# A change to a kernel

A Trainium2 kernel in Tile. Each change is traced through the code before it is run; then its result is given, and at the end why.

## The inputs

From the reference program:

~~~python
kernel_name = 'mk_adj_preln_d2_adj_512_4bbcff'
def setup_inputs(seed: int = 0):
    np.random.seed(seed)
    _w = jnp.asarray
    def _rec_inputs():
        import jax
        import jax.numpy as jnp
        _gk = jax.random.key(seed)
        x = -0.0003929 + 0.9999 * jax.random.normal(jax.random.fold_in(_gk, 1), (128, 128, 512), jnp.float32)
        _w = (1.0 + jnp.arange(128, dtype=jnp.float32)) ** -0.5
        _w = _w / _w.mean()
        _pij = jnp.clip(0.0625 * _w[:, None] * _w[None, :], 0.0, 1.0)
        _a = jax.random.uniform(jax.random.fold_in(_gk, 2), (128, 128)) < _pij
        _a = jnp.logical_or(_a, jnp.eye(128, dtype=bool))
        _af = _a.astype(jnp.float32)
        _af = _af * jax.random.uniform(jax.random.fold_in(_gk, 3), (128, 128), jnp.float32, 0.05, 1)
        adj = _af
        return x, adj
    x, adj = _rec_inputs()
    def _L0_gnn_setup():
        import jax, jax.numpy as jnp
        import numpy as np
        B, N, D, O = (8, 4096, 512, 512)
        key = jax.random.key(seed)
        k1, k2, k3, k4 = jax.random.split(key, 4)
        x = jax.random.normal(k1, (B, N, D), dtype=jnp.float32)
        adj = jax.random.uniform(k2, (N, N), dtype=jnp.float32)
        weight = jax.random.normal(k3, (D, O), dtype=jnp.float32) * 0.02
        bias = jax.random.normal(k4, (O,), dtype=jnp.float32) * 0.02
        return {'x': x, 'adj': adj, 'weight': weight, 'bias': bias}
    _L0_gnn_all = _L0_gnn_setup()
    _L0_gnn_in = {k: v for k, v in _L0_gnn_all.items() if k in ('weight', 'bias', )}
    del _L0_gnn_all
    def _L1_gnn_setup():
        import jax, jax.numpy as jnp
        import numpy as np
        B, N, D, H = (16, 1025, 512, 8)
        LN_EPS = 1e-05
        def _make_mask(key, n):
            n_proto = n - 1
            adj = jax.random.bernoulli(key, 0.03, (n_proto, n_proto)).astype(jnp.float32)
            adj = jnp.clip(adj + adj.T + jnp.eye(n_proto, dtype=jnp.float32), 0.0, 1.0)
            mask = jnp.zeros((n, n), dtype=jnp.float32)
            mask = mask.at[0, :].set(1.0).at[:, 0].set(1.0)
            mask = mask.at[1:, 1:].set(adj)
            return mask
        key = jax.random.key(seed)
        ks = jax.random.split(key, 7)
        s = 1.0 / np.sqrt(D)
        return {'x': jax.random.normal(ks[0], (B, N, D), dtype=jnp.float32), 'w_qkv': jax.random.uniform(ks[1], (D, 3 * D), dtype=jnp.float32, minval=-s, maxval=s), 'w_proj': jax.random.uniform(ks[2], (D, D), dtype=jnp.float32, minval=-s, maxval=s), 'b_proj': jnp.zeros((D,), dtype=jnp.float32), 'ln_gamma': jnp.ones((D,), dtype=jnp.float32), 'ln_beta': jnp.zeros((D,), dtype=jnp.float32), 'attn_mask': _make_mask(ks[3], N)}
    _L1_gnn_all = _L1_gnn_setup()
    _L1_gnn_in = {k: v for k, v in _L1_gnn_all.items() if k in ('w_qkv', 'w_proj', 'b_proj', 'ln_gamma', 'ln_beta', )}
    del _L1_gnn_all
    return {
        "x": x,
        "adj": adj,
        "L0_gnn_weight": _L0_gnn_in["weight"],
        "L0_gnn_bias": _L0_gnn_in["bias"],
        "L1_gnn_w_qkv": _L1_gnn_in["w_qkv"],
        "L1_gnn_w_proj": _L1_gnn_in["w_proj"],
        "L1_gnn_b_proj": _L1_gnn_in["b_proj"],
        "L1_gnn_ln_gamma": _L1_gnn_in["ln_gamma"],
        "L1_gnn_ln_beta": _L1_gnn_in["ln_beta"],
    }
~~~

## The kernel

This version passes the check below.

~~~python
import heapq
from contextlib import ExitStack
import concourse.bass as bass
import concourse.tile as tile
from concourse import mybir
from concourse.masks import make_identity
from concourse._compat import with_exitstack
F32 = mybir.dt.float32
AF = mybir.ActivationFunctionType
ALU = mybir.AluOpType
AX = mybir.AxisListType
P = 128
EPS = 1e-5
MASKED = 1e30
@with_exitstack
def kernel_body(
    ctx: ExitStack,
    tc: tile.TileContext,
    x: bass.AP,
    adj: bass.AP,
    w0: bass.AP,
    b0: bass.AP,
    w_qkv: bass.AP,
    w_proj: bass.AP,
    b_proj: bass.AP,
    gamma: bass.AP,
    beta: bass.AP,
    out: bass.AP,
):
    nc = tc.nc
    B, N, D = x.shape
    H = 8
    HD = D // H
    C = D // P
    G = 4
    Q, R = 4, 32
    F = D // 2
    assert N == P and HD * 2 == P and B % G == 0
    scale = HD ** -0.5
    const = ctx.enter_context(tc.tile_pool(name="const", bufs=1))
    work = ctx.enter_context(tc.tile_pool(name="work", bufs=2))
    stat = ctx.enter_context(tc.tile_pool(name="stat", bufs=8))
    dram = ctx.enter_context(tc.tile_pool(name="dram", bufs=3, space=bass.MemoryType.DRAM))
    psum = ctx.enter_context(tc.tile_pool(name="psum", bufs=1, space=bass.MemoryType.PSUM))
    ctx.enter_context(tc.manual_schedule())
    LATER = []
    X, H0, YT, X1, X1D, H1, H1T, WQ, QKT, V, S, PT, OT, O, X1B, LEFT0, LEFT1, LEFT2 = ({} for _ in range(18))
    def load(i):
        X[i] = work.tile([P, D], F32, name="x", bufs=6)
        nc.sync.dma_start(out=X[i], in_=x[i])
    for i in range(2):
        load(i)
    adj_sb = const.tile([P, P], F32)
    nc.scalar.dma_start(out=adj_sb, in_=adj)
    w0_sb = const.tile([P, 7, 2, F], F32)
    wp_sb = const.tile([P, 7, 2, F], F32)
    b0_b = const.tile([P, D], F32)
    bp_b = const.tile([P, D], F32)
    gamma_b = const.tile([P, D], F32)
    beta_b = const.tile([P, D], F32)
    def block(w, row, col):
        return w[row * F:(row + 1) * F, col:col + F].rearrange("(c p) o -> p c o", p=P)
    BLOCKS = (0, 4), (5, 3)
    def load_square(w_sb, w, engs):
        for row, places in enumerate(BLOCKS):
            for col, k in enumerate(places):
                engs[row].dma_start(out=w_sb[:, k], in_=block(w, row, col * F))
    def broadcast(eng, t, src):
        eng.dma_start(out=t, in_=src.partition_broadcast(P))
    def combine(eng, b11, b12, b21, b22, t1, t2, t3, t4):
        eng.tensor_tensor(t1, b12, b11, op=ALU.subtract)
        eng.tensor_tensor(t2, b22, t1, op=ALU.subtract)
        eng.tensor_tensor(t3, b22, b12, op=ALU.subtract)
        eng.tensor_tensor(t4, b21, t2, op=ALU.subtract)
    def combine_square(eng, w):
        combine(eng, w[:, 0], w[:, 4], w[:, 5], w[:, 3], w[:, 1], w[:, 2], w[:, 4], w[:, 6])
    load_square(w0_sb, w0, (nc.scalar, nc.sync))
    for i in range(2, 4):
        load(i)
    broadcast(nc.sync, b0_b, b0)
    KINDS = range(3)
    def qkv_block(kind, row, col):
        return block(w_qkv, row, 2 * D + col * F if kind == 2 else col * D + kind * F)
    SUMS = {(kind, k): dram.tile([P, 2, F], F32, name=f"wt{kind}{k}", bufs=1) for kind in KINDS for k in (1, 2, 4, 6)}
    def load_qkv(kind, *names):
        pieces = []
        for name, bufs, shape in names:
            t = work.tile(shape, F32, name=name, bufs=bufs)
            t = t if len(shape) == 2 else t.rearrange("p a b -> p (a b)") if len(shape) == 3 else \
                t.rearrange("p a b c -> p (a b c)")
            pieces += [t[:, n:n + D].rearrange("p (c o) -> p c o", c=2) for n in range(0, t.shape[1], D)]
        for n in range(4):
            nc.sync.dma_start(out=pieces[n], in_=qkv_block(kind, n // 2, n % 2))
        for k, n in enumerate((0, 4, 5, 3, 6, 2, 7)):
            WQ[0, kind, k] = pieces[n]
        return pieces
    def combine_qkv(eng, t, kind, pieces):
        bs, ts = pieces[:4], pieces[4:8]
        for n, (k, first, second) in enumerate(((1, 1, 0), (2, 3, None), (4, 3, 1), (6, 2, None))):
            second = bs[second] if second is not None else ts[n // 2]
            put(t + 1.5 * n, combine_one, eng, SUMS[kind, k], ts[n], bs[first], second)
    def combine_one(eng, d, t, a, b):
        eng.tensor_tensor(t, a, b, op=ALU.subtract)
        nc.sync.dma_start(out=d, in_=t)
    def fetch(g, kind, k):
        t = WQ[g, kind, k] = work.tile([P, 2, F], F32, name="wq", bufs=5)
        plain = {0: (0, 0), 3: (1, 1), 5: (1, 0)}
        nc.sync.dma_start(out=t, in_=qkv_block(kind, *plain[k]) if k in plain else SUMS[kind, k])
    ident = const.tile([P, P], F32)
    make_identity(nc, ident)
    minus_half = const.tile([P, 2], F32)
    nc.vector.memset(minus_half, -0.5)
    adjT = const.tile([P, P], F32)
    maskb = const.tile([P, P], F32)
    def turn_adj():
        def idle(n):
            p = psum.tile([P, P], F32, tag="c0", name="pidle", bufs=1)
            for _ in range(n):
                nc.tensor.matmul(p, lhsT=ident, rhs=ident, start=True, stop=True)
        idle(5)
        pa = psum.tile([P, P], F32, tag="at", name="pa", bufs=4)
        nc.tensor.transpose(pa, adj_sb, ident)
        nc.scalar.copy(adjT, pa)
        idle(8)
    def make_mask():
        edge = const.tile([P, P], F32)
        some = const.tile([P, 1], F32)
        nc.vector.tensor_scalar(edge, adj_sb, 0.0, None, op0=ALU.not_equal)
        nc.vector.tensor_reduce(some, edge, AX.X, ALU.max)
        nc.vector.reciprocal(some, some)
        nc.vector.tensor_scalar(some, some, 0.0, None, op0=ALU.mult)
        nc.vector.tensor_scalar(edge, edge, 1.0, MASKED, op0=ALU.subtract, op1=ALU.mult)
        nc.vector.tensor_scalar(maskb, edge, some, None, op0=ALU.add)
    def stats_of(srcs):
        w = len(srcs)
        mv = stat.tile([P, 2, nc.vector.BN_AGGR_DIM], F32, name="mv")[:, :w]
        for n, src in enumerate(srcs):
            st = stat.tile([P, nc.vector.BN_STATS_DIM], F32, name="st")
            nc.vector.bn_stats(st, src)
            nc.vector.bn_aggr(mv[:, n], st)
        ve = stat.tile([P, 2], F32, name="ve")[:, :w]
        nc.vector.tensor_scalar(ve, mv[:, :, 1], EPS, None, op0=ALU.add)
        rs = stat.tile([P, 2], F32, name="rs")[:, :w]
        nc.gpsimd.tensor_tensor(rs, ve, minus_half[:, :w], op=ALU.pow)
        shift = stat.tile([P, 2], F32, name="shift")[:, :w]
        def shifts():
            nc.vector.scalar_tensor_tensor(shift, mv[:, :, 0], -1.0, rs, op0=ALU.mult, op1=ALU.mult)
        return shifts, [dict(bias=shift[:, n:n + 1], scale=rs[:, n:n + 1]) for n in range(w)]
    def exchange(t, dst, src):
        w = src.shape[2]
        d = dram.tile([P, Q, w], F32, name=f"d{w}")
        nc.sync.dma_start(out=d, in_=src)
        put(t, exchange_back, dst, d)
    def exchange_back(dst, d):
        for q in range(Q):
            nc.sync.dma_start(out=dst[q * R:(q + 1) * R, :, :],
                              in_=d[:, q, :].rearrange("(n r) w -> r n w", n=Q))
    def left_factors(t, gap, a11, a12, a21, a22, name):
        s1, s2, s3, s4 = (work.tile(list(a11.shape), F32, name=f"{name}{k}", bufs=1) for k in range(4))
        def combine(k, *a):
            put(t + k * gap, lambda: nc.gpsimd.tensor_tensor(*a[:3], op=a[3]))
        combine(0, s1, a21, a22, ALU.add)
        combine(1, s2, s1, a11, ALU.subtract)
        combine(2, s4, a12, s2, ALU.subtract)
        combine(3, s3, a11, a21, ALU.subtract)
        return a11, s1, s2, s4, s3, a12, a22
    PLAN = (("x", "start", 0), ("y", "start", 3), ("x", "start", 1), ("y", "add", 1), ("x", "add", 3),
            ("z", "add", 0), ("x", "start", 2))
    def seven(tags, product, start, results, after):
        banks = {}
        for k, (b, how, n) in enumerate(PLAN):
            t = yield
            first = k in (0, 1, 5)
            if first:
                banks[b] = psum.tile([P, 2, F], F32, tag=tags[b], name="pz" if b == "z" else f"p{tags[b]}",
                                      bufs=4 if b == "z" else 1)
            product(k, banks[b], first, k in (3, 5, 6))
            if how == "start":
                put(t + after[k], start, n, banks[b])
            else:
                put(t + after[k], add, results[n], banks[b])
    def add(c, p):
        nc.vector.tensor_tensor(c, p.rearrange("p a f -> p (a f)")[:, :c.shape[1]] if len(c.shape) == 2 else p, c,
                                op=ALU.add)
    def norm0(j, t):
        pair = 2 * j, 2 * j + 1
        shifts, args = stats_of([X[i] for i in pair])
        put(t + 3, shifts)
        def relu(i, arg):
            h0 = H0[i] = work.tile([P, D], F32, name="h0", bufs=2)
            nc.scalar.activation(h0, X[i], AF.Relu, **arg)
        def bias(x_):
            nc.gpsimd.tensor_tensor(x_, x_, b0_b, op=ALU.add)
        for i, arg in zip(pair, args):
            put(h0_at(i), relu, i, arg)
            put(h0_at(i) + (6 if i < AHEAD else 2), bias, X[i])
    def mix(i, t):
        p = psum.tile([P, C, P], F32, tag="at", name="pmix", bufs=4)
        for c in range(C):
            nc.tensor.matmul(p[:, c, :], lhsT=H0[i][:, c * P:(c + 1) * P], rhs=adjT, start=True, stop=True)
        del H0[i]
        if i % 2 == 0:
            YT[i // 2] = work.tile([P, C, 2, P], F32, name="yT")
        put(t + 1, nc.scalar.copy, YT[i // 2][:, :, i % 2, :], p)
    def pair_left(j, t, gap, src, left, name):
        y = src.pop(j)
        left[j] = left_factors(t, gap, y[:, 0:2, 0, :], y[:, 2:4, 0, :], y[:, 0:2, 1, :], y[:, 2:4, 1, :], name)
    def pair_chain(left, w_sb, tiles, addend, x, y):
        def product(k, p, first, last):
            for c in range(2):
                nc.tensor.matmul(p[:, 0, :], lhsT=left[k][:, c, :], rhs=w_sb[:, k, c, :], start=first and c == 0,
                                 stop=last and c == 1, skip_group_check=True)
        results = [t[:, n * F:(n + 1) * F] for t in tiles for n in range(2)]
        def start(n, p):
            nc.vector.tensor_tensor(results[n], p[:, 0, :], addend[n // 2][:, n % 2 * F:(n % 2 + 1) * F], op=ALU.add)
        return seven({"x": x, "y": y, "z": "at"}, product, start, results, [1.0] * 7)
    def layer0_whole(i, t):
        p = whole(YT, i, lambda row, col: w0_sb[:, BLOCKS[row][col]])
        X1[i] = work.tile([P, D], F32, name="x1", bufs=4)
        put(t + 3.6, nc.vector.tensor_tensor, X1[i], p, X.pop(i), ALU.add)
    def layer0(j):
        for b in (2 * j, 2 * j + 1):
            X1[b] = work.tile([P, D], F32, name="x1", bufs=4)
        return pair_chain(LEFT0.pop(j), w0_sb, (X1[2 * j], X1[2 * j + 1]), (X.pop(2 * j), X.pop(2 * j + 1)),
                          "d0", "d1")
    def norm1(j, t):
        pair = 2 * j, 2 * j + 1
        shifts, args = stats_of([X1[i] for i in pair])
        put(t + 3, shifts)
        for n, (i, arg) in enumerate(zip(pair, args)):
            put(t + 3 + n, norm1_out, i, t + 3 + n, arg)
    def norm1_out(i, t, arg):
        h1 = work.tile([P, Q, C, R], F32, name="h1")
        nc.scalar.activation(h1.rearrange("p q c r -> p c q r"), X1[i].rearrange("p (c q r) -> p c q r", c=C, q=Q),
                             AF.Relu, **arg)
        H1[i] = work.tile([P, Q, C * R], F32, name="h1x")
        exchange(t + 4.5, H1[i], h1.rearrange("p q c r -> p q (c r)"))
        put(t + (1.5 if i >= AHEAD else 0), keep_x1, i)
    def keep_x1(i):
        if i >= AHEAD:
            nc.gpsimd.tensor_tensor(X1[i], X1[i], beta_b, op=ALU.add)
        X1D[i] = dram.tile([P, D], F32, name="x1d", bufs=20)
        nc.sync.dma_start(out=X1D[i], in_=X1.pop(i))
    def flip(i):
        g, j = divmod(i, G)
        if j == 0:
            H1T[g] = work.tile([P, C, G, P], F32, name="h1T")
        nc.vector.transpose(H1T[g][:, :, j, :].rearrange("p c (q r) -> p q c r", q=Q),
                            H1.pop(i).rearrange("p q (c r) -> p q c r", c=C))
    def group_left(g, t, gap):
        h = H1T.pop(g)
        LEFT1[g] = left_factors(t, gap, h[:, 0:2, 0:2, :], h[:, 2:4, 0:2, :], h[:, 0:2, 2:4, :], h[:, 2:4, 2:4, :], "hsum")
    def qkv(g, kind):
        if kind == 0:
            QKT[g] = [work.tile([P, 2 * C, 2, P], F32, name="qkT", bufs=3) for _ in range(2)]
        if kind == 2:
            V[g] = [work.tile([P, 2, D], F32, name="v", bufs=3) for _ in range(2)]
            results = [t[:, :, n * F:(n + 1) * F] for t in V[g] for n in range(2)]
        else:
            results = [t[:, n * C + 2 * kind:n * C + 2 * kind + 2].rearrange("p m b n -> p m (b n)")
                       for t in QKT[g] for n in range(2)]
        def product(k, p, first, last):
            left, w = LEFT1[g][k], WQ.pop((g, kind, k))
            for half in range(2):
                for c in range(2):
                    if kind == 2:
                        lhsT, rhs = left[:, c, half, :], w[:, c, :]
                    else:
                        lhsT, rhs = w[:, c, half * P:(half + 1) * P], left[:, c].rearrange("p b n -> p (b n)")
                    nc.tensor.matmul(p[:, half, :], lhsT=lhsT, rhs=rhs, start=first and half == 0 and c == 0,
                                     stop=last and c == 1, skip_group_check=True)
        def start(n, p):
            nc.scalar.copy(results[n], p)
        odd = (3 * g + kind) % 2
        after = [1.9] * 7
        if kind == 2:
            after[1] = 6.2
        return seven({"x": f"c{odd}", "y": f"c{1 - odd}", "z": "at"}, product, start, results, after)
    def scores(i, t):
        g, j = divmod(i, G)
        qk = QKT[g][j // 2]
        ps = [psum.tile([P, C, P], F32, tag="at", name=f"ps{e}", bufs=4) for e in range(2)]
        for c in range(C):
            for e in range(2):
                r = slice(e * HD, (e + 1) * HD)
                nc.tensor.matmul(ps[e][:, c, :], lhsT=qk[r, c, j % 2, :], rhs=qk[r, C + c, j % 2, :],
                                 start=True, stop=True)
        put(t + 1, softmax_mask, i, ps)
    def softmax_mask(i, ps):
        s = work.tile([P, 2 * C, P], F32, name="s", bufs=2)
        m4 = maskb.unsqueeze(1).to_broadcast([P, C, P])
        for e in range(2):
            nc.vector.tensor_tensor(s[:, e * C:(e + 1) * C, :], ps[e], m4, op=ALU.add)
        put(softmax_at(i), softmax_max, i, softmax_at(i), s)
    def softmax_max(i, t, s):
        mx = stat.tile([P, H], F32, name="mx")
        nc.vector.tensor_reduce(mx, s, AX.X, ALU.max)
        nc.vector.tensor_scalar(mx, mx, -scale, None, op0=ALU.mult)
        put(t + 1.4, softmax_exp, i, t + 1.4, s, mx)
    def spare(i):
        return i > LATE and i % 2
    def late(n):
        if not LATER:
            t = work.tile([P, C, G, P], F32, name="h1T").rearrange("p (n c) j m -> p n (c j m)", n=2)
            LATER.extend(t[:, n].rearrange("p (q w) -> p q w", q=Q) for n in range(2))
        return LATER[n]
    def softmax_exp(i, t, s, shift):
        e = late(0) if spare(i) else work.tile([P, Q, H * R], F32, name="e", bufs=1)
        e = e.rearrange("p q (h r) -> p q h r", h=H)
        sm = stat.tile([P, H], F32, name="sm")
        def exps(heads):
            for h in heads:
                nc.scalar.activation(e[:, :, h, :], s[:, h, :].rearrange("p (q r) -> p q r", q=Q), AF.Exp,
                                     bias=shift[:, h:h + 1], scale=scale, accum_out=sm[:, h:h + 1])
        exps(range(H // 2))
        put(t + 2, exps, range(H // 2, H))
        put(t + 4.2, softmax_divide, i, t + 4.2, e, sm)
    def softmax_divide(i, t, e, sm):
        nc.vector.reciprocal(sm, sm)
        nc.gpsimd.tensor_tensor(e, e, sm.unsqueeze(1).unsqueeze(3).to_broadcast([P, Q, H, R]), op=ALU.mult)
        S[i] = late(1) if spare(i) else work.tile([P, Q, H * R], F32, name="sx", bufs=1)
        exchange(max(t + 5, read_at(i)), S[i], e.rearrange("p q h r -> p q (h r)"))
    def flip_probs(i):
        PT[i] = work.tile([P, 2 * C, P], F32, name="pT", bufs=2)
        nc.vector.transpose(PT[i].rearrange("p h (q r) -> p q h r", q=Q),
                            S.pop(i).rearrange("p q (h r) -> p q h r", h=H))
    def attend(i, t):
        v = V[i // G][i % G // 2][:, i % 2, :]
        p = psum.tile([P, C, P], F32, tag="at", name="po", bufs=4)
        for c in range(C):
            for e in range(2):
                h = (2 * c + e) * HD
                nc.tensor.matmul(p[e * HD:(e + 1) * HD, c, :], lhsT=v[:, h:h + HD],
                                 rhs=PT[i][:, e * C + c, :], start=True, stop=True)
        del PT[i]
        if i % 2 == 0:
            OT[i // 2] = work.tile([P, C, 2, P], F32, name="oT")
        put(t + 1.2, nc.scalar.copy, OT[i // 2][:, :, i % 2, :], p)
    def project(j):
        for b in (2 * j, 2 * j + 1):
            O[b] = work.tile([P, D], F32, name="o", bufs=4)
        return pair_chain(LEFT2.pop(j), wp_sb, (O[2 * j], O[2 * j + 1]), (bp_b, bp_b), "d1", "d0")
    def whole(src, i, rhs):
        p = psum.tile([P, 2, F], F32, tag=f"d{i % 2}", name=f"pd{i % 2}", bufs=1)
        y = src[i // 2] if i % 2 == 0 else src.pop(i // 2)
        for c in range(C):
            for col in range(2):
                nc.tensor.matmul(p[:, col, :], lhsT=y[:, c, i % 2, :], rhs=rhs(c // 2, col)[:, c % 2, :],
                                 start=c == 0 and col == 0, stop=c == C - 1, skip_group_check=True)
        return p.rearrange("p a f -> p (a f)")
    def project_whole(i, t):
        p = whole(OT, i, lambda row, col: wp_b12 if (row, col) == (0, 1) else wp_sb[:, BLOCKS[row][col]])
        O[i] = work.tile([P, D], F32, name="o", bufs=4)
        put(t + 3.6, nc.vector.tensor_tensor, O[i], p, bp_b, ALU.add)
    def reload(i):
        X1B[i] = work.tile([P, D], F32, name="x", bufs=6) if i >= LATE else work.tile([P, D], F32, name="x1b", bufs=2)
        nc.sync.dma_start(out=X1B[i], in_=X1D.pop(i))
    def finish(batches, t):
        shifts, args = stats_of([O[i] for i in batches])
        put(t + 3, shifts)
        for n, (i, arg) in enumerate(zip(batches, args)):
            put(t + 1 + 3 * n, lambda i=i: nc.gpsimd.tensor_tensor(X1B[i], X1B[i], O[i], op=ALU.add))
            put(t + 3 + 3 * n, finish_out, i, t + 3 + 3 * n, arg)
    def finish_out(i, t, arg):
        n = work.tile([P, D], F32, name="t", bufs=2)
        nc.scalar.activation(n, O.pop(i), AF.Identity, **arg)
        put(t + 1.5, lambda: nc.gpsimd.tensor_tensor(n, n, gamma_b, op=ALU.mult))
        put(t + 3, finish_last, i, n, X1B.pop(i))
    def finish_last(i, n, x1):
        if i < AHEAD:
            nc.gpsimd.tensor_tensor(n, n, beta_b, op=ALU.add)
        nc.gpsimd.tensor_tensor(n, n, x1, op=ALU.add)
        nc.sync.dma_start(out=out[i], in_=n)
    SLOT, SHORT, STEP = 17.8, 9.6, 4.3
    BEGIN, LAST, AHEAD = -3, B - G, 8
    START = BEGIN * SHORT - 38.5
    later, count = [], [0]
    def put(t, f, *a):
        count[0] += 1
        heapq.heappush(later, (t, count[0], f, a))
    def when(i, us):
        return i * SLOT + us if i >= 0 else i * SHORT + us * SHORT / SLOT
    def mix_at(i):
        return START + i * STEP if i < AHEAD else when(i - 10, (11.6, 9.2)[i % 2])
    def h0_at(i):
        if i < AHEAD:
            return mix_at(i) - (4.6 if i else 1.2)
        return when(i - 11 - i % 2, 13.2 if i % 2 else 12)
    def run(make, times):
        c = []
        def step(t, k):
            if k == 0:
                c.append(make())
                next(c[0])
            try:
                c[0].send(t)
            except StopIteration:
                pass
        for k, t in enumerate(times):
            put(t, step, t, k)
    LATE = LAST - G
    AT = {key: [] for key in "asQpD"}
    t, last = when(LATE, 0), ""
    for key in ("aassQQpQpQpQpQppQp" "aassQQpQpQpQpQppQpQQQQQ" "aassQpQppQp" "aassppQp" "QpQppQpppp"
                "aaD" "aaDDD"):
        AT[key].append(t)
        t += dict(a=0.9, s=0.9, Q=1.73, p=0.87, D=3.46)[key]
        t += 0.2 * (key != last and "a" in (key, last) or key != last and "s" in (key, last))
        last = key
    TAIL = when(LATE, 0)
    def scores_at(i):
        return when(i - i % 2, 2 + i % 2) if i < LATE else AT["s"][i - LATE]
    def softmax_at(i):
        if i < LATE:
            return when(i, 0.5) if i % 2 else scores_at(i) + 3
        return TAIL + (5, 13, 26, 35, 58, 63.5, 70.5, 76)[i - LATE]
    def read_at(i):
        if i < LATE:
            return when(i + 1, 9) if i % 2 else 0
        return TAIL + (16, 24, 37, 46, 69, 74.5, 81.5, 87)[i - LATE]
    def flip_at(i):
        if i < LATE:
            return when(i + 1, 15) if i % 2 else when(i + 2, 7.4)
        return TAIL + (27, 29.5, 56, 58, 73, 78.5, 89.3, 91)[i - LATE]
    def attend_at(i):
        return when(i - i % 2 + 4, i % 2) if i < LATE - 4 else AT["a"][i - LATE + 4]
    PAIR = ((5.6, 8.2, 10.8, 12.5, 15.0, 15.9, 18.5), (3.2, 5.8, 8.4, 10.1, 12.7, 13.5, 16.1))
    GROUP = (3.9, 6.5, 9.05, 13.3, 16.75), (1.5, 4.1, 6.7, 11.0, 14.4)
    for i in range(B):
        if i >= 4:
            put(START - 3 + i if i < 6 else mix_at(i - 6) + 10 if i < AHEAD else when(max(i - 13, (i - 16) / 2), 0), load, i)
        put(mix_at(i), mix, i, mix_at(i))
        put(scores_at(i), scores, i, scores_at(i))
        put(flip_at(i), flip_probs, i)
        put(attend_at(i), attend, i, attend_at(i))
    for j in range(B // 2):
        a, b = 2 * j, 2 * j + 1
        i = a - 8
        if a < AHEAD:
            t = mix_at(a) - (8.5 if a else 5)
            put(t, norm0, j, t)
            for n in (a, b):
                t = mix_at(n) + 5.2
                put(t, layer0_whole, n, t)
            t += 4.4
            flips = (t + 11.7, t + 12.7) if a < G else (t + 16, t + 17)
        else:
            t = when(i - 3, 5.2)
            put(t, norm0, j, t)
            t = when(i - 1, 12)
            put(t, pair_left, j, t, 2.5, YT, LEFT0, "ysum")
            run(lambda j=j: layer0(j), [when(i, p) for p in PAIR[0]])
            t = when(i, PAIR[0][6]) + 1.5
            flips = when(i + 2, 7.5), when(i + 2, 9)
        put(t, norm1, j, t)
        put(flips[0], flip, a)
        put(flips[1], flip, b)
        i = a + 5
        t = attend_at(b) + 2
        if b < LAST:
            put(t, pair_left, j, t, 3.4 if i < LATE else 1.5, OT, LEFT2, "osum")
            n = 7 * (a - LATE + 4) // 2
            times = [when(i, p) for p in PAIR[1]] if i < LATE else AT["p"][n:n + 7]
            run(lambda j=j: project(j), times)
            ends = [((a, b), when(i + 1, 1.2) if i < LATE else times[6] + 2.2)]
        else:
            ends = []
            for n in (a, b):
                t = AT["D"][n - LAST]
                put(t, project_whole, n, t)
                ends.append(((n,), t + 4.6))
        for batches, t in ends:
            for n in batches:
                put(t - 7 + 3 * (n % 2), reload, n)
            put(t, finish, batches, t)
    steps = []
    for g in range(B // G):
        i = g * G - 3
        t, gap = (START + 36.2, 1.4) if g == 0 else (when(i - 1, 13), 4) if i < LATE else (TAIL + 9.8, 2.2)
        put(t, group_left, g, t, gap)
        times = sorted(when(i + n, p) for n in range(G) for p in GROUP[(i + n) % 2] + ((13.1,) if n == 0 else ()))
        if i + G > LATE:
            n = sum(t < TAIL for t in times)
            times[n:] = AT["Q"][:5] if g == LATE // G else AT["Q"][5:]
        for kind in KINDS:
            run(lambda g=g, kind=kind: qkv(g, kind), times[7 * kind:7 * kind + 7])
        steps += [(t, g, n // 7, n % 7) for n, t in enumerate(times)]
    for n, (t, *a) in enumerate(steps):
        if a[0]:
            put(steps[n - 4][0] + 0.1, fetch, *a)
    put(START - 6, turn_adj)
    put(when(-2, 2), make_mask)
    for kind, (t, tiles) in enumerate((
            (START + 25, (("sx", 1, [P, Q, H * R]), ("pT", 2, [P, 2 * C, P]), ("s", 2, [P, 2 * C, P]), ("e", 1, [P, Q, H * R]))),
            (START + 37, (("pT", 2, [P, 2 * C, P]), ("s", 2, [P, 2 * C, P])) + (("o", 4, [P, D]),) * 4),
            (START + 48, (("oT", 2, [P, C, 2, P]),) * 2 + (("x1b", 2, [P, D]),) * 2 + (("t", 2, [P, D]),) * 2))):
        put(t - 12, lambda kind=kind, t=t, tiles=tiles: combine_qkv(nc.vector, t, kind, load_qkv(kind, *tiles)))
    put(when(-2, 9), combine_square, nc.gpsimd, w0_sb)
    put(START + 8, broadcast, nc.sync, beta_b, beta)
    put(when(0, 12), load_square, wp_sb, w_proj, (nc.sync, nc.sync))
    put(when(1, 3), broadcast, nc.sync, bp_b, b_proj)
    put(when(1, 4), broadcast, nc.sync, gamma_b, gamma)
    put(when(2, 12), combine_square, nc.gpsimd, wp_sb)
    wp_b12 = w0_sb[:, 1]
    put(when(LATE - 1, 6), nc.sync.dma_start, wp_b12, block(w_proj, 0, F))
    while later:
        t, _, f, a = heapq.heappop(later)
        f(*a)
_INS = ["x", "adj", "L0_gnn_weight", "L0_gnn_bias", "L1_gnn_w_qkv", "L1_gnn_w_proj", "L1_gnn_b_proj",
        "L1_gnn_ln_gamma", "L1_gnn_ln_beta"]
_OUTS = [((128, 128, 512), "float32")]
def kernel(**inputs):
    import numpy as _np
    import concourse.bacc as _bacc
    import concourse.tile as _tile
    from concourse import mybir as _mybir
    from concourse.bass_utils import run_bass_kernel_spmd as _run
    nc = _bacc.Bacc("TRN2", target_bir_lowering=False, num_devices=1)
    arrays, args = {}, []
    for name in _INS:
        a = _np.ascontiguousarray(inputs[name])
        arrays[f"in_{name}_dram"] = a
        args.append(nc.dram_tensor(f"in_{name}_dram", a.shape, _mybir.dt.from_np(a.dtype), kind="ExternalInput").ap())
    for i, (shape, dtype) in enumerate(_OUTS):
        dt = _mybir.dt.from_np(_np.dtype(dtype))
        args.append(nc.dram_tensor(f"out_{i}_dram", shape, dt, kind="ExternalOutput").ap())
    with _tile.TileContext(nc) as tc:
        kernel_body(tc, *args)
    r = _run(nc, [arrays], core_ids=[0])
    got = tuple(r.results[0][f"out_{i}_dram"] for i in range(len(_OUTS)))
    return got[0]
~~~

## The check

Each version is built for the chip and then run in the instruction-level simulator with its race detector on. The run must end, and the outputs must be finite and agree with the reference within bounds. A version can fail by a data race, a semaphore race, a deadlock, NaN or inf, wrong values, a read of memory that it has not written, or a refusal by the build. The simulator fills memory that was never written with NaN and refuses most reads of bytes that still belong to an earlier tile. Tile gives a tile its slot at its first write; tiles of one tag take their slots in the order in which the code first writes them, while other ready work may be reordered; a deadlock over slots is found when the kernel is built.

## Change 1, to the kernel above

~~~diff
--- before.py
+++ after.py
@@ -43,10 +43,11 @@
     dram = ctx.enter_context(tc.tile_pool(name="dram", bufs=3, space=bass.MemoryType.DRAM))
     psum = ctx.enter_context(tc.tile_pool(name="psum", bufs=1, space=bass.MemoryType.PSUM))
     ctx.enter_context(tc.manual_schedule())
+    XS = 8
     LATER = []
-    X, H0, YT, X1, X1D, H1, H1T, WQ, QKT, V, S, PT, OT, O, X1B, LEFT0, LEFT1, LEFT2 = ({} for _ in range(18))
+    X, H0, YT, X1D, H1, H1T, WQ, QKT, V, S, PT, OT, O, X1B, LEFT0, LEFT1, LEFT2 = ({} for _ in range(17))
     def load(i):
-        X[i] = work.tile([P, D], F32, name="x", bufs=6)
+        X[i] = work.tile([P, D], F32, name="x", bufs=XS)
         nc.sync.dma_start(out=X[i], in_=x[i])
     for i in range(2):
         load(i)
@@ -144,13 +145,14 @@
         nc.gpsimd.tensor_tensor(rs, ve, minus_half[:, :w], op=ALU.pow)
         shift = stat.tile([P, 2], F32, name="shift")[:, :w]
         def shifts():
-            nc.vector.scalar_tensor_tensor(shift, mv[:, :, 0], -1.0, rs, op0=ALU.mult, op1=ALU.mult)
+            for n in range(w):
+                nc.vector.tensor_scalar(shift[:, n:n + 1], mv[:, n, 0:1], rs[:, n:n + 1], -1.0, op0=ALU.mult, op1=ALU.mult)
         return shifts, [dict(bias=shift[:, n:n + 1], scale=rs[:, n:n + 1]) for n in range(w)]
-    def exchange(t, dst, src):
-        w = src.shape[2]
+    def exchange(t, b, dst=None):
+        w = b.shape[2]
         d = dram.tile([P, Q, w], F32, name=f"d{w}")
-        nc.sync.dma_start(out=d, in_=src)
-        put(t, exchange_back, dst, d)
+        nc.sync.dma_start(out=d, in_=b)
+        put(t, exchange_back, b if dst is None else dst, d)
     def exchange_back(dst, d):
         for q in range(Q):
             nc.sync.dma_start(out=dst[q * R:(q + 1) * R, :, :],
@@ -216,37 +218,33 @@
         return seven({"x": x, "y": y, "z": "at"}, product, start, results, [1.0] * 7)
     def layer0_whole(i, t):
         p = whole(YT, i, lambda row, col: w0_sb[:, BLOCKS[row][col]])
-        X1[i] = work.tile([P, D], F32, name="x1", bufs=4)
-        put(t + 3.6, nc.vector.tensor_tensor, X1[i], p, X.pop(i), ALU.add)
+        put(t + 3.6, nc.vector.tensor_tensor, X[i], p, X[i], ALU.add)
     def layer0(j):
-        for b in (2 * j, 2 * j + 1):
-            X1[b] = work.tile([P, D], F32, name="x1", bufs=4)
-        return pair_chain(LEFT0.pop(j), w0_sb, (X1[2 * j], X1[2 * j + 1]), (X.pop(2 * j), X.pop(2 * j + 1)),
-                          "d0", "d1")
+        x01 = X[2 * j], X[2 * j + 1]
+        return pair_chain(LEFT0.pop(j), w0_sb, x01, x01, "d0", "d1")
     def norm1(j, t):
         pair = 2 * j, 2 * j + 1
-        shifts, args = stats_of([X1[i] for i in pair])
+        shifts, args = stats_of([X[i] for i in pair])
         put(t + 3, shifts)
         for n, (i, arg) in enumerate(zip(pair, args)):
             put(t + 3 + n, norm1_out, i, t + 3 + n, arg)
     def norm1_out(i, t, arg):
-        h1 = work.tile([P, Q, C, R], F32, name="h1")
-        nc.scalar.activation(h1.rearrange("p q c r -> p c q r"), X1[i].rearrange("p (c q r) -> p c q r", c=C, q=Q),
+        h1 = H1[i] = work.tile([P, Q, C, R], F32, name="h1", bufs=4)
+        nc.scalar.activation(h1.rearrange("p q c r -> p c q r"), X[i].rearrange("p (c q r) -> p c q r", c=C, q=Q),
                              AF.Relu, **arg)
-        H1[i] = work.tile([P, Q, C * R], F32, name="h1x")
-        exchange(t + 4.5, H1[i], h1.rearrange("p q c r -> p q (c r)"))
+        exchange(t + 4.5, h1.rearrange("p q c r -> p q (c r)"))
         put(t + (1.5 if i >= AHEAD else 0), keep_x1, i)
     def keep_x1(i):
         if i >= AHEAD:
-            nc.gpsimd.tensor_tensor(X1[i], X1[i], beta_b, op=ALU.add)
+            nc.gpsimd.tensor_tensor(X[i], X[i], beta_b, op=ALU.add)
         X1D[i] = dram.tile([P, D], F32, name="x1d", bufs=20)
-        nc.sync.dma_start(out=X1D[i], in_=X1.pop(i))
+        nc.sync.dma_start(out=X1D[i], in_=X.pop(i))
     def flip(i):
         g, j = divmod(i, G)
         if j == 0:
             H1T[g] = work.tile([P, C, G, P], F32, name="h1T")
         nc.vector.transpose(H1T[g][:, :, j, :].rearrange("p c (q r) -> p q c r", q=Q),
-                            H1.pop(i).rearrange("p q (c r) -> p q c r", c=C))
+                            H1.pop(i))
     def group_left(g, t, gap):
         h = H1T.pop(g)
         LEFT1[g] = left_factors(t, gap, h[:, 0:2, 0:2, :], h[:, 2:4, 0:2, :], h[:, 0:2, 2:4, :], h[:, 2:4, 2:4, :], "hsum")
@@ -287,15 +285,15 @@
                                  start=True, stop=True)
         put(t + 1, softmax_mask, i, ps)
     def softmax_mask(i, ps):
-        s = work.tile([P, 2 * C, P], F32, name="s", bufs=2)
-        m4 = maskb.unsqueeze(1).to_broadcast([P, C, P])
+        s = late(0) if spare(i) else work.tile([P, Q, H * R], F32, name="s", bufs=2)
+        s = s.rearrange("p q (h r) -> p h q r", h=H)
+        m4 = maskb.rearrange("p (q r) -> p q r", q=Q).unsqueeze(1).to_broadcast([P, C, Q, R])
         for e in range(2):
-            nc.vector.tensor_tensor(s[:, e * C:(e + 1) * C, :], ps[e], m4, op=ALU.add)
+            nc.vector.tensor_tensor(s[:, e * C:(e + 1) * C], ps[e].rearrange("p c (q r) -> p c q r", q=Q), m4, op=ALU.add)
         put(softmax_at(i), softmax_max, i, softmax_at(i), s)
     def softmax_max(i, t, s):
         mx = stat.tile([P, H], F32, name="mx")
-        nc.vector.tensor_reduce(mx, s, AX.X, ALU.max)
-        nc.vector.tensor_scalar(mx, mx, -scale, None, op0=ALU.mult)
+        nc.vector.tensor_reduce(mx, s, AX.XY, ALU.max)
         put(t + 1.4, softmax_exp, i, t + 1.4, s, mx)
     def spare(i):
         return i > LATE and i % 2
@@ -305,21 +303,21 @@
             LATER.extend(t[:, n].rearrange("p (q w) -> p q w", q=Q) for n in range(2))
         return LATER[n]
     def softmax_exp(i, t, s, shift):
-        e = late(0) if spare(i) else work.tile([P, Q, H * R], F32, name="e", bufs=1)
-        e = e.rearrange("p q (h r) -> p q h r", h=H)
+        nc.scalar.mul(shift, shift, -scale)
         sm = stat.tile([P, H], F32, name="sm")
         def exps(heads):
             for h in heads:
-                nc.scalar.activation(e[:, :, h, :], s[:, h, :].rearrange("p (q r) -> p q r", q=Q), AF.Exp,
-                                     bias=shift[:, h:h + 1], scale=scale, accum_out=sm[:, h:h + 1])
+                nc.scalar.activation(s[:, h], s[:, h], AF.Exp, bias=shift[:, h:h + 1], scale=scale,
+                                     accum_out=sm[:, h:h + 1])
         exps(range(H // 2))
         put(t + 2, exps, range(H // 2, H))
-        put(t + 4.2, softmax_divide, i, t + 4.2, e, sm)
+        put(t + 4.2, softmax_divide, i, t + 4.2, s, sm)
     def softmax_divide(i, t, e, sm):
         nc.vector.reciprocal(sm, sm)
+        e = e.rearrange("p h q r -> p q h r")
         nc.gpsimd.tensor_tensor(e, e, sm.unsqueeze(1).unsqueeze(3).to_broadcast([P, Q, H, R]), op=ALU.mult)
         S[i] = late(1) if spare(i) else work.tile([P, Q, H * R], F32, name="sx", bufs=1)
-        exchange(max(t + 5, read_at(i)), S[i], e.rearrange("p q h r -> p q (h r)"))
+        exchange(max(t + 5, read_at(i)), e.rearrange("p q h r -> p q (h r)"), S[i])
     def flip_probs(i):
         PT[i] = work.tile([P, 2 * C, P], F32, name="pT", bufs=2)
         nc.vector.transpose(PT[i].rearrange("p h (q r) -> p q h r", q=Q),
@@ -353,7 +351,7 @@
         O[i] = work.tile([P, D], F32, name="o", bufs=4)
         put(t + 3.6, nc.vector.tensor_tensor, O[i], p, bp_b, ALU.add)
     def reload(i):
-        X1B[i] = work.tile([P, D], F32, name="x", bufs=6) if i >= LATE else work.tile([P, D], F32, name="x1b", bufs=2)
+        X1B[i] = work.tile([P, D], F32, name="x", bufs=XS) if i >= LATE else work.tile([P, D], F32, name="x1b", bufs=2)
         nc.sync.dma_start(out=X1B[i], in_=X1D.pop(i))
     def finish(batches, t):
         shifts, args = stats_of([O[i] for i in batches])
@@ -362,8 +360,8 @@
             put(t + 1 + 3 * n, lambda i=i: nc.gpsimd.tensor_tensor(X1B[i], X1B[i], O[i], op=ALU.add))
             put(t + 3 + 3 * n, finish_out, i, t + 3 + 3 * n, arg)
     def finish_out(i, t, arg):
-        n = work.tile([P, D], F32, name="t", bufs=2)
-        nc.scalar.activation(n, O.pop(i), AF.Identity, **arg)
+        n = O.pop(i)
+        nc.scalar.activation(n, n, AF.Identity, **arg)
         put(t + 1.5, lambda: nc.gpsimd.tensor_tensor(n, n, gamma_b, op=ALU.mult))
         put(t + 3, finish_last, i, n, X1B.pop(i))
     def finish_last(i, n, x1):
@@ -491,9 +489,9 @@
     put(START - 6, turn_adj)
     put(when(-2, 2), make_mask)
     for kind, (t, tiles) in enumerate((
-            (START + 25, (("sx", 1, [P, Q, H * R]), ("pT", 2, [P, 2 * C, P]), ("s", 2, [P, 2 * C, P]), ("e", 1, [P, Q, H * R]))),
-            (START + 37, (("pT", 2, [P, 2 * C, P]), ("s", 2, [P, 2 * C, P])) + (("o", 4, [P, D]),) * 4),
-            (START + 48, (("oT", 2, [P, C, 2, P]),) * 2 + (("x1b", 2, [P, D]),) * 2 + (("t", 2, [P, D]),) * 2))):
+            (START + 25, (("sx", 1, [P, Q, H * R]), ("pT", 2, [P, 2 * C, P]), ("s", 2, [P, Q, H * R]), ("v", 3, [P, 2, D]))),
+            (START + 37, (("pT", 2, [P, 2 * C, P]), ("s", 2, [P, Q, H * R])) + (("o", 4, [P, D]),) * 4),
+            (START + 48, (("oT", 2, [P, C, 2, P]),) * 2 + (("x1b", 2, [P, D]),) * 2 + (("qkT", 3, [P, 2 * C, 2, P]),)))):
         put(t - 12, lambda kind=kind, t=t, tiles=tiles: combine_qkv(nc.vector, t, kind, load_qkv(kind, *tiles)))
     put(when(-2, 9), combine_square, nc.gpsimd, w0_sb)
     put(START + 8, broadcast, nc.sync, beta_b, beta)
~~~

### Trace

1. Hunks in order.
- `x` tag gets `XS = 8` slots (was 6), and `X1` is gone.
- `shifts` becomes one `tensor_scalar` per batch.
- `exchange(t, b, dst=None)` may read back into its source tile.
- `layer0_whole` and `layer0` write their sum into `X[i]`. `norm1`, `norm1_out` and `keep_x1` read `X`; `h1` has 4 slots, `h1x` goes, and `flip` reads `h1` as `[P,Q,C,R]`.
- `softmax_mask` writes `s` in `(q h r)` layout, taking `late(0)` for spare batches.
- `softmax_max` reduces over XY; the scaling by `-scale` moves to ScalarE.
- `softmax_exp` runs in place on `s`, and tag `e` goes.
- `reload` uses `XS`. `finish_out` normalises `O` in place, and tag `t` goes.
- The layer-1 weight staging borrows `v` and `qkT` instead of `e` and `t`.

2. Space. In KiB per partition: `x` +4, `x1` −8, `h1` +4, `h1x` −4, `e` −4, `t` −4. The total falls, so this closes.

3. Shift. `mv[:, n, 0:1]` times pointer `rs[:, n:n+1]`, then times −1, equals the former −mean·rs. The pointer is fp32 `[P,1]`, as the Trainium skill's Vector engine page allows. `rs` is written by the `pow` before `put(t + 3, shifts)`. Closed.

4. In-place layer 0. Does a product or add see an already changed addend? `start(n, p)` runs once per n in `PLAN` (n = 0, 3, 1, 2), reading and writing the same half of `X`; later `add` steps accumulate on it. `norm0`'s ReLU read `X[i]`, and the bias was added, earlier in program order. Closed.

5. `x` slots. Batch i takes the slot of i−8. For a = 8, the pair chain ends at when(0, 18.5) and `keep_x1` falls near when(1, 9); load(16) is at when(3, 0). Early, load(8) is at when(-4, 0) = −38.4, while X[0] is dropped near −50. X[7] is dropped near −24, before load(15) at when(2, 0). Closed.

6. `h1` read back in place. The DMA into `d` reads `h1`, then `exchange_back` writes `h1` from `d`. Both tiles are tracked, so the write follows the completed read. `H1[i]` keeps the `p q c r` order that `flip` now transposes. Four slots hold two pairs. Closed.

7. Staging counts. Kind 0: sx 2, pT 2, s 2, v 2 pieces = 8. Kind 2: oT 2+2, x1b 1+1, qkT 4 = 10, with the highest index used 7. The borrowed `qkT` tile is released once the last kind-2 product of group 0 has run, near when(0, 14.4). Group 1 starts at when(1, 1.5). The borrowed `v` leaves two slots for `V[0]`. Closed.

8. Softmax arithmetic. The `s` view is `[P, H, Q, R]`; heads e·C+c match `ps[e][:, c]`. XY reduces q and r, giving `[P, H]`. `nc.scalar.mul(shift, shift, -scale)` runs before the exps. The in-place exp reads and writes the same elements, and the divide uses the `p h q r -> p q h r` view, restoring the former exchange order. Closed for non-spare batches.

9. Spare batches. B = 128, LAST = 124, LATE = 120, so 121, 123, 125 and 127 share `late(0)`. Is `s` overwritten while still in use? Walking the `AT` string gives `s` times relative to TAIL: 2.0, 3.1, 24.4, 25.5, 55.45, 56.55, 68.32, 69.42. Masks come 1 later. The divides, which also issue the DMA out, come at softmax_at + 5.6: 121 at 18.6, 123 at 40.6, 125 at 69.1. Masks: 123 at 26.5, 125 at 57.55, 127 at 70.42. Each divide precedes the next mask. No overwrite.

10. Where does `late(0)` get its slot? It is `work.tile([P, C, G, P], F32, name="h1T")`, tag `h1T`, 2 slots. `H1T[31]` is first written by `flip(124)` at when(118, 7.5) and takes the slot of `H1T[29]`. The `LATER` tile is next, so it needs the slot of `H1T[30]`. Previously its first write was in `softmax_exp(121)` at TAIL + 13 + 1.4 = 14.4. Now it is `softmax_mask(121)` at TAIL + 3.1 + 1 = 4.1.

11. When does `H1T[30]` end? `left_factors` returns `a11, s1, s2, s4, s3, a12, a22`, with a11, a12 and a22 raw views of `h`. `qkv(30, 2)` therefore reads the tile at k = 5 and k = 6. Times for g = 30: i = 117, 5+1+5+5 = 16 entries lie below TAIL, and `times[16:] = AT["Q"][:5]` = 4.0, 5.93, 8.53, 11.13, 13.73. These are kind 2, k = 2..6. The last reader is issued at 13.73: after the new first write at 4.1, but before the old one at 14.4.

12. Does VectorE's wait close a cycle? The mask of 121 is a VectorE `tensor_tensor`, issued at 4.1, and it needs the slot that matmul k = 6 (13.73) releases. By `PLAN`, k = 4 and k = 6 both use bank x (`c0`, since 3·30+2 is even). k = 4 ends with `add` on VectorE at 8.53 + 1.9 = 10.43, reading bank x. Matmul k = 6 writes that bank, so it must wait for the add. The add stands behind the mask of 121 on VectorE. The Trainium skill's tensor engine page calls the VectorE queue strict FIFO, and matmuls start and complete in order. Hence mask(121) → slot → matmul k = 6 → add of k = 4 → behind mask(121): a closed circle.

13. Could reordering break it? Only if the add at 10.43 is moved ahead of the mask on VectorE. `ctx.enter_context(tc.manual_schedule())` together with hand-timed `put` calls points to the written order being kept; its exact rule is not printed. This is the remaining doubt.

14. Remaining places. `O` kept until the output DMA: pair 116 finishes near 33 and pair 120 begins at 59.4; O[124] is written near 91.7, after pair 120's last use near 85.2. O[126] is written near 101, after pair 122 ends near 96.5. Closed. `late(1)` as `S` is unchanged apart from order.

15. Weighing. Arithmetic, slot counts and space hold. The one fault is the ten-unit earlier first write of the `h1T` spare tile, while `H1T[30]` still has readers that depend on later VectorE work. In written order it is a deadlock over slots, expected to be found at the build.

Verdict before the run: it deadlocks (chance of passing: 13 in 100).

### Result

The version deadlocked.

~~~text
DeadlockException: Deadlock detected!
Tile h1T_21336 (needed by I-21337, InstTensorTensor from kernel.py::292) is waiting for a slot of tag 'h1T' (without tag= or offset=, a tile's tag is its name) of pool 'work' (bufs=2); all of that tag's slots are held by h1T_20409, h1T_21074.
If the tiles on a line above must be live at the same time, raise bufs= for their tag or give some of them another tag.
  line 525, in kernel: with _tile.TileContext(nc) as tc:
~~~

## Trying a fix

Steps 10 to 12 found this fault. I-21337 at kernel.py::292 is the mask of batch 121, whose first write needs h1T_21336, the LATER tile. Likely h1T_20409 is H1T[30] and h1T_21074 is H1T[31]. Batch 121 needs memory free at 4.1; `s` has it.

~~~diff
--- before.py
+++ after.py
@@ -286,5 +286,5 @@
         put(t + 1, softmax_mask, i, ps)
     def softmax_mask(i, ps):
-        s = late(0) if spare(i) else work.tile([P, Q, H * R], F32, name="s", bufs=2)
+        s = work.tile([P, Q, H * R], F32, name="s", bufs=2)
         s = s.rearrange("p q (h r) -> p h q r", h=H)
         m4 = maskb.rearrange("p (q r) -> p q r", q=Q).unsqueeze(1).to_broadcast([P, C, Q, R])
~~~

Batch 121 takes the `s` slot of 119, whose divide is near TAIL - 11.7. Batch 123 masks at 26.5, after the divide of 121 at 18.6; later pairs have wider gaps. The `LATER` tile is now first written by the read-back into `late(1)` at 24, after the matmul at 13.73. No space is added. The remaining risk is a value or slot fault that the build stop hid, perhaps in the in-place `O` or the borrowed staging tiles. Chance of passing: 87 in 100.

The patched version passed the check.

The run confirms the cure in the build and the simulator; the patched version was not run on a chip. It gives up `late(0)` as `s` for batches 121, 123, 125 and 127, so that half of the spare tile is now unused. "later pairs have wider gaps" is false: batch 124 divides at 63.6 and 126 masks at 69.32; 125 divides at 69.1 and 127 masks at 70.42. Each divide still comes first.

## Why change 1 failed

The rule is from the code and the message: where `manual_schedule` keeps each engine's written order, a tile's first write needs a slot whose last readers do not depend on later work of the same engine. Before the change the spare tile was protected by its place: its first write, an exp on ScalarE at TAIL + 14.4, stood 0.67 behind the last product of group 30. The message shows only the slot wait; the rest of the circle is from the code.

On a chip. The build stops while the instructions are being ordered, so no program exists and nothing reaches a chip.

The trace in hindsight. The forecast was right; steps 10 to 12 decided it. Two side numbers are false. Step 5: "`keep_x1` falls near when(1, 9)": 20 + 3 + 1.5 = 24.5 puts batch 8 at when(1, 6.7), and batch 9 at when(1, 7.7). Step 7: "near when(0, 14.4)": group 0 ends at batch index 0, which takes `GROUP[0]`, so the last product is at when(0, 16.75), still before when(1, 1.5). Neither affects the verdict. Step 13 rested on the unprinted rule of `manual_schedule`; the result settles that the mask could not get round the slot wait. The patched version, which moves only the masks' buffer, bears this out.

To carry over. When a change under `manual_schedule` moves the first write of a tile sharing a tag to an earlier step, list the last uses of the tiles holding its slots, and check that at least one of these tiles has no last use that stands behind that write on the same engine, or that waits on that write or on work behind it.
